# A change to a kernel

A Trainium2 kernel in raw Bass for eight cores. Each change is traced through the code before it is run; then its result is given, and at the end why.

## The inputs

From the reference program:

~~~python
kernel_name = 'mk_seq_preln_d1_jaxref_1024_e7882f'
def setup_inputs(seed: int = 0):
    np.random.seed(seed)
    _w = jnp.asarray
    def _L0_attn_setup():
        import jax, jax.numpy as jnp
        import numpy as np
        import math
        EMBED_DIM = 1024
        NUM_HEADS = 16
        NUM_KV_HEADS = 16
        DEPTH = 12
        HEAD_DIM = EMBED_DIM // NUM_HEADS // 2
        LAMBDA_INIT = 0.8 - 0.6 * math.exp(-0.3 * DEPTH)
        EPS = 1e-05
        THETA = 0.0001
        def rope(q):
            b, s, h, d = q.shape
            pos = jnp.arange(s, dtype=jnp.float32)[:, None]
            freq = 1.0 / THETA ** (2.0 * jnp.arange(d // 2, dtype=jnp.float32) / d)
            ang = pos * freq
            cos = jnp.cos(ang)[None, :, None, :].astype(q.dtype)
            sin = jnp.sin(ang)[None, :, None, :].astype(q.dtype)
            qr = q.reshape(b, s, h, d // 2, 2)
            q0, q1 = (qr[..., 0], qr[..., 1])
            out = jnp.stack([q0 * cos - q1 * sin, q0 * sin + q1 * cos], axis=-1)
            return out.reshape(q.shape)
        key = jax.random.key(seed)
        ks = jax.random.split(key, 10)
        d = EMBED_DIM
        sd = 1.0 / math.sqrt(d)
        return {'x': jax.random.normal(ks[0], (1, 2048, d), dtype=jnp.float32), 'Wq': jax.random.normal(ks[1], (d, d), dtype=jnp.float32) * sd, 'Wk': jax.random.normal(ks[2], (d, d), dtype=jnp.float32) * sd, 'Wv': jax.random.normal(ks[3], (d, d), dtype=jnp.float32) * sd, 'Wo': jax.random.normal(ks[4], (d, d), dtype=jnp.float32) * sd, 'lambda_q1': jax.random.normal(ks[5], (HEAD_DIM,), dtype=jnp.float32) * 0.1, 'lambda_k1': jax.random.normal(ks[6], (HEAD_DIM,), dtype=jnp.float32) * 0.1, 'lambda_q2': jax.random.normal(ks[7], (HEAD_DIM,), dtype=jnp.float32) * 0.1, 'lambda_k2': jax.random.normal(ks[8], (HEAD_DIM,), dtype=jnp.float32) * 0.1, 'subln_g': jnp.ones((2 * HEAD_DIM,), dtype=jnp.float32)}
    _L0_attn_in = _L0_attn_setup()
    def _L0_ffn_setup():
        import jax, jax.numpy as jnp
        import numpy as np
        B, S, D, E = (4, 4096, 1024, 8)
        key = jax.random.key(seed)
        ks = jax.random.split(key, 6)
        scale = 1.0 / np.sqrt(D)
        return {'tokens': jax.random.normal(ks[0], (B, S, D), dtype=jnp.float32), 'gate_w': jax.random.normal(ks[1], (D, E), dtype=jnp.float32) * scale, 'w0': jax.random.normal(ks[2], (D, D), dtype=jnp.float32) * scale, 'b0': jax.random.normal(ks[3], (D,), dtype=jnp.float32) * 0.01, 'w1': jax.random.normal(ks[4], (D, D), dtype=jnp.float32) * scale, 'b1': jax.random.normal(ks[5], (D,), dtype=jnp.float32) * 0.01}
    _L0_ffn_in = _L0_ffn_setup()
    _d = {
        "L0_attn_x": _L0_attn_in["x"],
        "L0_attn_Wq": _L0_attn_in["Wq"],
        "L0_attn_Wk": _L0_attn_in["Wk"],
        "L0_attn_Wv": _L0_attn_in["Wv"],
        "L0_attn_Wo": _L0_attn_in["Wo"],
        "L0_attn_lambda_q1": _L0_attn_in["lambda_q1"],
        "L0_attn_lambda_k1": _L0_attn_in["lambda_k1"],
        "L0_attn_lambda_q2": _L0_attn_in["lambda_q2"],
        "L0_attn_lambda_k2": _L0_attn_in["lambda_k2"],
        "L0_attn_subln_g": _L0_attn_in["subln_g"],
        "L0_ffn_gate_w": _L0_ffn_in["gate_w"],
        "L0_ffn_w0": _L0_ffn_in["w0"],
        "L0_ffn_b0": _L0_ffn_in["b0"],
        "L0_ffn_w1": _L0_ffn_in["w1"],
        "L0_ffn_b1": _L0_ffn_in["b1"],
    }
    _x0 = _d["L0_attn_x"]
    _d["L0_attn_x"] = jax.random.normal(jax.random.fold_in(jax.random.key(seed), 1), (4, 4096, 1024), dtype=_x0.dtype)
    del _x0
    return _d
~~~

## The kernel

This version passes the check below. Parts that the changes do not touch are left out, as marked.

~~~python
import numpy as np
import ml_dtypes
import concourse.bass as bass
import concourse.mybir as mybir
from concourse.bass_utils import run_bass_kernel_spmd
from contextlib import ExitStack
F32 = mybir.dt.float32
BF16 = mybir.dt.bfloat16
AF = mybir.ActivationFunctionType
ALU = mybir.AluOpType
AX = mybir.AxisListType
B, S, D = 4, 4096, 1024
QT = 2048
NT = 32
NCH = 8
LAMBDA_INIT = 0.8 - 0.6 * float(np.exp(-3.6))
EPS = 1e-5
SCALE = float(1.0 / np.sqrt(32.0))
NU = 32
US = 2 * NT
NTL = NU * US
RING = 12
GROUP = 8
XB = 8
BURSTS = tuple(range(3, US, 4))
NORM_STEP = 26
ROOT_STEPS = (22, 25)
class Count:
    def __init__(self):
        self.n = 0
    def up(self, by=1):
        self.n += by
        return self.n
def unit_order():
    order = [(p, qc) for p in range(4) for qc in range(3)]
    order += [(p, qc) for qc in range(2) for p in (4, 5)]
    order += [(p, qc) for qc in range(2) for p in (6, 7)]
    order += [(p, 2) for p in range(4, 8)]
    order += [(p, 3) for p in range(8)]
    return order
ORDER = unit_order()
FRESH = [u == 0 or ORDER[u][0] != ORDER[u - 1][0] for u in range(32)]
TAIL_AT = (19 * 8, 19 * 8 + 34, 19 * 8 + 68)
CHUNK_AT = {19: 0, 23: 1, 27: 2}
def unit(u):
    return ORDER[u]
def load_number(u):
    return sum(FRESH[:u + 1]) - 1
def last_unit(n):
    return max(u for u in range(NU) if load_number(u) == n)
def key_seq(u, m):
    return 2 * load_number(u) + m
def key_end(ks):
    return (2 * last_unit(ks // 2) + ks % 2 + 1) * NT
def value_seq(u):
    return load_number(u)
def value_end(vs):
    return (2 * last_unit(vs) + 2) * NT
def chunk_stored(qc, b, u):
    return 16 * sum(1 for v in range(u + 1) if ORDER[v][1] == qc and v % 2 == b)
def burst_of(ls):
    return (BURSTS.index(ls) // 2, BURSTS.index(ls) % 2) if ls in BURSTS else (None, None)
def norm_of(u):
    if u < 15 and u % 5 in (1, 2, 3):
        return (u // 5 + 1, u % 5 - 1)
    return None
def side_of(u, k):
    g = 8 * u + k
    if g < 120:
        q, s = g // 40 + 1, g % 40
        if s < 16:
            return (("k", q, s // 2, s % 2),)
        if s < 24:
            return (("q", q, (s - 16) // 2, s % 2),)
        return (("v", q, s - 24),)
    for c in range(3):
        if 0 <= g - TAIL_AT[c] < 34:
            return tail_of(c, g - TAIL_AT[c])
    return ()
def tail_slot(u, k):
    for c in range(3):
        if 0 <= 8 * u + k - TAIL_AT[c] < 34:
            return c, 8 * u + k - TAIL_AT[c]
    return None, None
def tail_of(c, s):
    if s < 8:
        return (("wo", c, s // 2, s % 2),)
    if 9 <= s < 15:
        pair = []
        for h in (2 * (s - 9), 2 * (s - 9) + 1):
            pair.append(("g", c, h // 3) if h % 3 == 2 else ("t", c, h // 3, h % 3))
        return tuple(pair)
    if 15 <= s < 23:
        return (("e", c, 0, (s - 15) // 2, (s - 15) % 2),)
    if 24 <= s < 32:
        return (("e", c, 1, (s - 24) // 2, (s - 24) % 2),)
    return ()
def part_of(labels, half):
    if len(labels) == 2:
        return labels[half], 0, NCH
    if len(labels) == 1:
        return labels[0], 4 * half, 4 * half + 4
    return None, 0, 0
def value_order():
    values, sums, k, g = [], [], 0, 0
    for i in range(NTL + US):
        u, ls = i // US, i % US
        slot, half = burst_of(ls)
        busy = u < NU and slot is not None and part_of(side_of(u, slot), half)[0]
        due, group = [], None
        if not busy and g < NTL // GROUP and i >= GROUP * g + GROUP + 1:
            group = g
            g += 1
        elif not busy:
            while k < NTL and k <= i - 2 and len(due) < 2:
                if k % NT == 0 and k > 0 and i < k + 4:
                    break
                due.append(k)
                k += 1
        values.append(due)
        sums.append(group)
    return values, sums
def use_numbers():
    use, rot = {}, {}
    def add(label):
        use[label] = len(use)
        if label[0] in "kq" and label[-1] == 1:
            rot[label[:3]] = len(rot)
    for t in range(NT + 4):
        c, part = t // 4 - 1, t % 4
        if c < 0:
            continue
        if part == 0:
            add(("k", 0, c, 0))
            add(("k", 0, c, 1))
        elif part == 1 and c < 4:
            add(("q", 0, c, 0))
            add(("q", 0, c, 1))
        elif part >= 2:
            add(("v", 0, 2 * c + part - 2))
        if c == 4 and part == 1:
            add(("n", 0, 0))
            add(("n", 0, 2))
    add(("n", 0, 1))
    first = len(use)
    for u in range(NU + 1):
        for ls in range(US):
            k, half = burst_of(ls)
            if ls == NORM_STEP and norm_of(u):
                add(("n",) + norm_of(u))
            if u < NU and k is not None:
                label, lo, hi = part_of(side_of(u, k), half)
                if label and lo == 0:
                    add(label)
    last = len(use)
    for s in range(34):
        for label in tail_of(3, s):
            add(label)
    return use, rot, first, last
USE, ROT, FIRST_MAIN, FIRST_END = use_numbers()
VALUES, SUMS = value_order()
def stored_all(kind, q, b):
    return 32 * sum(1 for k, r in ROT.items() if k[:2] == (kind, q) and r % 2 == b)
def square_set(q, ev):
    if q == 0:
        return ((0, None), (0, ("n", 0, 0)), (1, None))[ev]
    return ((0, ("n", 0, 1) if q == 1 else ("n", q - 1, 2)),
            (1, ("n", 0, 2) if q == 1 else ("n", q - 1, 1)),
            (0, ("n", q, 0)))[ev]
def build_program():
    nc = bass.Bass("TRN2", target_bir_lowering=False)
    def din(name, shape, dt=F32):
        return nc.dram_tensor(name, shape, dt, kind="ExternalInput").ap()
    def dint(name, shape, dt=BF16):
        return nc.dram_tensor(name, shape, dt, kind="Internal").ap()
    x_d = din("x", [S, D])
    wk_d = din("wk", [D, D])
    wq_d = din("wq", [D, D])
# ... lines 179 to 193 left out
    out_d = nc.dram_tensor("out", [QT, D], F32, kind="ExternalOutput").ap()
    K_s = dint("K_s", [4, 2, 128, S])
    Q_s = dint("Q_s", [4, 2, 128, QT])
    V_s = dint("V_s", [8, 128, NT * 128])
    M_s = dint("M_s", [4, 8, 512])
    attn_s = dint("attn_s", [D, QT])
    st = ExitStack()
    def sem(name):
        return st.enter_context(nc.semaphore(name))
    def sb(scope, name, shape, dt):
        return scope.enter_context(nc.sbuf_tensor(name, shape, dt))
    def ps(scope, name, shape, dt):
        return scope.enter_context(nc.psum_tensor(name, shape, dt))
# ... lines 207 to 241 left out
    s_satt = sem("s_satt")
    s_zb = sem("s_zb")
    s_xy = sem("s_xy")
    s_zf = sem("s_zf")
    s_cu = sem("s_cu")
    s_cl = sem("s_cl")
    s_cr = sem("s_cr")
    s_can = sem("s_can")
    s_ast = [[sem(f"s_ast{i}_{b}") for b in range(2)] for i in range(4)]
    s_w2 = sem("s_w2")
# ... lines 252 to 285 left out
    xvs.close()
    Vb = [sb(st, f"Vb{i}", [128, NT * 128], BF16) for i in range(2)]
    Qb = [[sb(st, f"Qb{i}_{m}", [128, 512], BF16) for m in range(2)] for i in range(3)]
    xs = sb(st, "xs", [128, 512], F32)
    asum = sb(st, "asum", [128, 512], F32)
    zt = sb(st, "zt", [128, 512], F32)
    zp = sb(st, "zp", [128, 16], F32)
    zr = sb(st, "zr", [64, 16], F32)
# ... lines 294 to 296 left out
    zi = sb(st, "zi", [128, 16], F32)
    zrep = zt
    hbs = ExitStack()
    hb = [sb(hbs, f"hb{i}", [128, D], BF16) for i in range(2)]
# ... lines 301 to 349 left out
    psY = ps(st, "psY", [128, 512], F32)
    psZ = ps(st, "psZ", [128, 512], F32)
    psP = ps(st, "psP", [128, 512], F32)
    pro = ExitStack()
# ... lines 354 to 362 left out
    PRO_BANKS = (psP, psX, psY, psZ, pr[0], pr[1])
    END_BANKS = (psP, pn[0], pn[1], pn[2], pn[3])
    def bank_of(label):
        k = USE[label]
        if k < FIRST_MAIN:
            return PRO_BANKS[k % 6]
        if k < FIRST_END:
            return psP
        return END_BANKS[(k - FIRST_END) % 5]
    def taken_before(label):
        k = USE[label]
        if k < FIRST_MAIN:
            return max(k - 5, 0)
        return k if k < FIRST_END else k - 4
    hT_v = hT.rearrange("p (c t) -> p c t", c=NCH)
    attn_v = attn_s.rearrange("(g p) t -> p g t", p=128)
    def sync_program(sp):
        def load_tile(t):
            if t >= XB:
                sp.wait_ge(s_h, t - XB + 1)
            sp.dma_start(out=xb[t % XB][:, :], in_=x_d[t * 128:(t + 1) * 128, :]
                         ).then_inc(s_xld[t % XB], 16)
# ... lines 385 to 416 left out
        def load_values(u):
            vs, p = value_seq(u), unit(u)[0]
            for i in range(2):
                sp.wait_ge(s_vst[p // 2][i], 128)
            if vs >= 2:
                sp.wait_ge(s_satt, value_end(vs - 2))
            sp.dma_start(out=Vb[vs % 2][:, :], in_=V_s[p, :, :]).then_inc(s_vld[vs % 2], 16)
        def load_queries(u):
# ... lines 425 to 429 left out
            if u >= 3:
                sp.wait_ge(s_smm, US * (u - 2))
            for m in range(2):
                for hd in range(2):
# ... lines 434 to 439 left out
        def load_shifts(u):
            p = unit(u)[0]
            q, b = p // 2, u % 3
            sp.wait_ge(s_mst, 16 * (q + 1))
            for m in range(2):
                for hd in range(2):
                    m8 = 4 * (p % 2) + 2 * hd + m
                    sp.dma_start(out=Qb[b][m][64 * hd + 32:64 * hd + 33, :],
                                 in_=M_s[q, m8:m8 + 1, :]).then_inc(s_qld[b], 16)
        def load_chunk(c):
            for b in range(2):
                sp.wait_ge(s_ast[c][b], chunk_stored(c, b, NU - 1))
            if c == 0:
                sp.wait_ge(s_w2, 16)
            else:
                sp.wait_ge(s_pu, USE[("wo", c - 1, 3, 1)] + 1)
            sp.dma_start(out=attT.rearrange("p (g t) -> p g t", g=NCH)[:, :, :],
                         in_=attn_v[:, :, c * 512:(c + 1) * 512]).then_inc(s_atl, 16)
            for t in range(4):
# ... lines 459 to 461 left out
                sp.dma_start(out=x1[t][:, :], in_=x_d[r:r + 128, :]).then_inc(s_x1l[t], 16)
        for u in range(NU):
            new = FRESH[u]
            if new:
# ... lines 466 to 477 left out
    def tensor_program(te):
        te.wait_ge(s_idb, 16)
        def open_use(label):
            if taken_before(label) > 0:
                te.wait_ge(s_pe, taken_before(label))
            return bank_of(label)
        def project(label, lo, hi):
            kind, q = label[0], label[1]
            bank = open_use(label) if lo == 0 else bank_of(label)
            if lo == 0:
                te.wait_ge({"k": s_wk, "q": s_wq, "v": s_wv}[kind], 16 * (q + 1))
            if kind == "v":
                for n in range(2 * lo, 2 * hi):
                    tl, cc = n // NCH, n % NCH
                    tok = cc * S + (2 * label[2] + tl) * 128
                    mm = te.matmul(bank.rearrange("p (r t c) -> p r t c", r=2, t=2)[:, :, tl, :],
                                   hT[:, tok:tok + 128],
                                   wv[:, cc * 256:cc * 256 + 256].rearrange("p (r c) -> p r c", r=2),
                                   start=(cc == 0), stop=(cc == NCH - 1), skip_group_check=True)
            else:
                c, e = label[2], label[3]
                w = wk if kind == "k" else wq
                for cc in range(lo, hi):
                    mm = te.matmul(bank[:, :], w[:, cc * 256 + e * 128:cc * 256 + e * 128 + 128],
                                   hT[:, cc * S + c * 512:cc * S + c * 512 + 512],
                                   start=(cc == 0), stop=(cc == NCH - 1), skip_group_check=True)
            if hi == NCH:
                mm.then_inc(s_pu, 1)
        def norms(q, ev):
            bank = open_use(("n", q, ev))
            sq = (sqA, sqB)[square_set(q, ev)[0]]
            c0 = 4 if ev == 1 else 0
            te.wait_ge(s_sqv, ROT[("q", q, 3) if ev == 2 else ("k", q, c0 + 3)] + 1)
            for j in range(4):
                mm = te.matmul(bank[32 * j:32 * j + 32, :], blk8[:, :], sq[j][:, :],
                               start=True, stop=True, tile_position=(0, 32 * j),
                               skip_group_check=True)
            mm.then_inc(s_pu, 1)
        for t in range(NT + 4):
            if t < NT:
                te.wait_ge(s_h, t + 1)
                if t >= 2:
# ... lines 520 to 542 left out
        def score_tile(i):
            u, m, j = i // US, i // NT % 2, i % NT
            p = i % 2
            ks = key_seq(u, m)
# ... lines 547 to 559 left out
        def value_tile(k):
            n, j = k // NT, k % NT
            vs, p0 = value_seq(n // 2), k % RING * 1024
            if j == 0:
                te.wait_ge(s_vld[vs % 2], 16 * (vs // 2 + 1))
                if n >= 1:
                    te.wait_ge(s_xy, n)
            te.wait_ge(s_se, k + 1)
            for kh, bank in ((0, psX), (1, psY)):
                r = 64 * kh
                for hd in range(2):
                    mm = te.matmul(bank[hd * 64:hd * 64 + 64, :],
                                   Vb[vs % 2][r:r + 64, j * 128 + hd * 64:j * 128 + hd * 64 + 64],
                                   pt[r:r + 64, p0 + hd * 512:p0 + hd * 512 + 512],
                                   start=(j == 0), stop=(j == NT - 1), tile_position=(r, hd * 64),
                                   skip_group_check=True)
            mm.then_inc(s_satt, 1)
        def sum_tiles(g):
            k = GROUP * g
            n, j = k // NT, k % NT
            if j == 0 and n >= 1:
                te.wait_ge(s_zf, n)
            te.wait_ge(s_se, k + GROUP)
            for q in range(GROUP):
                p0 = (k + q) % RING * 1024
                for hd in range(2):
                    c0 = 64 * (q % 2) + 32 * hd
                    mm = te.matmul(psZ[c0:c0 + 32, :], ones32[:, :],
                                   pt[:, p0 + hd * 512:p0 + hd * 512 + 512],
                                   start=(j == 0 and q < 2), stop=(j == NT - GROUP and q >= GROUP - 2),
                                   tile_position=(0, c0), skip_group_check=True)
            mm.then_inc(s_zb, 1)
        def out_proj(label, lo, hi):
            _, c, t, h = label
            bank = open_use(label) if lo == 0 else bank_of(label)
            if lo == 0:
                te.wait_ge(s_w2, 16 * 6)
                te.wait_ge(s_atl, 16 * (c + 1))
            for cc in range(lo, hi):
                mm = te.matmul(bank[:, :], attT[:, cc * 512 + t * 128:cc * 512 + t * 128 + 128],
                               wo[:, cc * D + h * 512:cc * D + h * 512 + 512],
                               start=(cc == 0), stop=(cc == NCH - 1), skip_group_check=True)
            if hi == NCH:
                mm.then_inc(s_pu, 1)
        def turn_h2(label, lo, hi):
            _, c, t, a = label
            bank = open_use(label) if lo == 0 else bank_of(label)
            if lo == 0:
                te.wait_ge(s_h2, 4 * c + t + 1)
            for j in range(lo // 2, hi // 2):
                f = (4 * a + j) * 128
                mm = te.transpose(bank[:, j * 128:j * 128 + 128], h2[t % 2][:, f:f + 128], identf[:, :])
            if hi == NCH:
                mm.then_inc(s_pu, 1)
        def gate(label, lo, hi):
            _, c, t = label
            bank = open_use(label) if lo == 0 else bank_of(label)
            if lo == 0:
                te.wait_ge(s_pe, USE[("t", c, t, 1)] + 1)
            for cc in range(lo, hi):
                mm = te.matmul(bank[:, 0:8], h2f[t % 2][:, cc * 128:cc * 128 + 128],
                               gwf[:, cc * 8:cc * 8 + 8], start=(cc == 0), stop=(cc == NCH - 1),
                               skip_group_check=True)
            if hi == NCH:
                mm.then_inc(s_pu, 1)
        def expert(label, lo, hi):
            _, c, e, t, h = label
            bank = open_use(label) if lo == 0 else bank_of(label)
            if lo == 0:
                te.wait_ge(s_h2t, 8 * c + 2 * t + 2)
            for cc in range(lo, hi):
                mm = te.matmul(bank[:, :], h2T[t][:, cc * 128:cc * 128 + 128],
                               wT[e][:, cc * D + h * 512:cc * D + h * 512 + 512],
                               start=(cc == 0), stop=(cc == NCH - 1), skip_group_check=True)
            if hi == NCH:
                mm.then_inc(s_pu, 1)
        def side(label, lo, hi):
            kind = label[0]
            if kind in "kqv":
                project(label, lo, hi)
            elif kind == "wo":
                out_proj(label, lo, hi)
            elif kind == "t":
                turn_h2(label, lo, hi)
            elif kind == "g":
                gate(label, lo, hi)
            else:
                expert(label, lo, hi)
        for i in range(NTL + US):
            u, ls = i // US, i % US
            if i < NTL:
                score_tile(i)
            if SUMS[i] is not None:
                sum_tiles(SUMS[i])
            for k in VALUES[i]:
                value_tile(k)
            if u < NU and ls == NORM_STEP and norm_of(u):
                norms(norm_of(u)[0], norm_of(u)[1])
            slot, half = burst_of(ls)
            if u < NU and slot is not None:
                label, lo, hi = part_of(side_of(u, slot), half)
                if label:
                    side(label, lo, hi)
        te.wait_ge(s_se, NTL)
        for s in range(34):
            for label in tail_of(3, s):
                side(label, 0, NCH)
    def vector_program(ve):
        dv = Count()
        def step(inst):
            inst.then_inc(s_dv, 1)
            ve.wait_ge(s_dv, dv.up())
        ve.memset(ones8[:, :], 1.0)
        def lambda_products():
            ve.wait_ge(s_cst, 80)
            ve.tensor_scalar(gg[:, :], gvec[:, :], float(1.0 - LAMBDA_INIT), None, op0=ALU.mult)
            ve.tensor_tensor(lamp[:, 0:32], lamv[:, 0:32], lamv[:, 32:64], op=ALU.mult)
            step(ve.tensor_tensor(lamp[:, 32:64], lamv[:, 64:96], lamv[:, 96:128], op=ALU.mult))
            ve.reduce_sum(lamr[:, 0:1], lamp[:, 0:32], axis=AX.X)
            ve.reduce_sum(lamr[:, 1:2], lamp[:, 32:64], axis=AX.X).then_inc(s_lam, 1)
        def lambda_weight():
            ve.wait_ge(s_lam, 2)
            step(ve.tensor_tensor(lamr[:, 4:5], lamr[:, 2:3], lamr[:, 3:4], op=ALU.subtract))
            step(ve.tensor_scalar(lamneg[:, :], lamr[:, 4:5], float(LAMBDA_INIT), -1.0, op0=ALU.add,
                                  op1=ALU.mult))
        def stats(t):
            a, o = t % XB, 2 * (t % XB)
            b0 = 12 * (t % 2)
            ve.wait_ge(s_xld[a], 16 * (t // XB + 1))
            ve.bn_stats(bst[:, b0:b0 + 6], xb[a][:, 0:512])
            step(ve.bn_stats(bst[:, b0 + 6:b0 + 12], xb[a][:, 512:1024]))
            step(ve.bn_aggr(mv[:, o:o + 2], bst[:, b0:b0 + 12]))
            ve.tensor_scalar(rsp[:, a:a + 1], mv[:, o + 1:o + 2], float(EPS), None, op0=ALU.add
                             ).then_inc(s_var, 1)
        def shift(t):
            a, o = t % XB, 2 * (t % XB)
            ve.wait_ge(s_rstd, t + 1)
            ve.tensor_scalar(rsp[:, 16 + a:17 + a], mv[:, o:o + 1], rsp[:, 8 + a:9 + a], -1.0,
                             op0=ALU.mult, op1=ALU.mult).then_inc(s_nmr, 1)
        def rotate(label):
# ... lines 700 to 708 left out
            if e == 0:
                ve.tensor_tensor(tec[:, :], bank[:, :], cs, op=ALU.mult)
                ve.tensor_tensor(tes[:, :], bank[:, :], sn, op=ALU.mult).then_inc(s_pe, 1)
            else:
                ve.tensor_tensor(tos[:, :], bank[:, :], sn, op=ALU.mult)
                ve.tensor_tensor(toc[:, :], bank[:, :], cs, op=ALU.mult).then_inc(s_pe, 1)
        def keep_values(label):
            _, q, vt = label
            ve.wait_ge(s_pu, USE[label] + 1)
            if vt >= 2:
                ve.wait_ge(s_vst[q][vt % 2], 16 * (vt // 2))
            elif q >= 1:
                ve.wait_ge(s_vst[q - 1][vt % 2], 128)
            ve.tensor_copy(vst[vt % 2][:, :], bank_of(label)[:, :]).then_inc(s_pe, 1)
        def largest(q, ev):
            label = ("n", q, ev)
            ve.wait_ge(s_pu, USE[label] + 1)
            ve.reduce_max(red[:, :], bank_of(label)[:, :], axis=AX.X).then_inc(s_pe, 1)
            ve.wait_ge(s_pe, USE[label] + 1)
            for j in range(4):
                i = ve.tensor_copy(mx[:, 4 * ev + j:4 * ev + j + 1], red[32 * j:32 * j + 32, :])
            step(i)
        def shift_product():
            ve.reduce_max(mx[:, 12:13], mx[:, 0:8], axis=AX.X)
            step(ve.reduce_max(mx[:, 13:14], mx[:, 8:12], axis=AX.X))
            ve.tensor_tensor(mx[:, 14:15], mx[:, 12:13], mx[:, 13:14], op=ALU.mult).then_inc(s_mp, 1)
        def shift_row(q):
            ve.wait_ge(s_ms, q + 1)
            if q >= 1:
                ve.wait_ge(s_mst, 16 * q)
            ve.tensor_scalar(mrow[:, :], ones8[:, :], mx[0:8, 15:16], -1.0, op0=ALU.mult,
                             op1=ALU.mult).then_inc(s_mr, 1)
        for t in range(3):
            stats(t)
        shift(0)
        for t in range(NT + 5):
            if t + 1 < NT:
                shift(t + 1)
            if t + 3 < NT:
                stats(t + 3)
            if t == 3:
                lambda_products()
            if t == 6:
                lambda_weight()
            c, part = (t - 1) // 4 - 1, (t - 1) % 4
            if c < 0:
                continue
            if part == 0:
                rotate(("k", 0, c, 0))
                rotate(("k", 0, c, 1))
            elif part == 1 and c < 4:
                rotate(("q", 0, c, 0))
                rotate(("q", 0, c, 1))
            elif part >= 2:
                keep_values(("v", 0, 2 * c + part - 2))
            if c == 4 and part == 1:
                largest(0, 0)
                largest(0, 2)
        largest(0, 1)
        shift_product()
        shift_row(0)
        def take_group(n):
            ve.wait_ge(s_satt, (n + 1) * NT)
            step(ve.tensor_copy(xs[:, :], psX[:, :]))
            ve.tensor_tensor(asum[:, :], xs[:, :], psY[:, :], op=ALU.add).then_inc(s_xy, 1)
            ve.wait_ge(s_zb, (n + 1) * NT // GROUP)
            ve.transpose(zt[:, :], psZ[:, :]).then_inc(s_zf, 1)
            ve.wait_ge(s_zf, n + 1)
        def invert():
            zt3 = zt.rearrange("p (b r) -> p b r", r=32)
            step(ve.tensor_tensor(zr[0:64, :], zt3[0:64, :, 0], zt3[64:128, :, 0], op=ALU.add))
            step(ve.reciprocal(zr[0:64, :], zr[0:64, :]))
            for part in range(4):
                h0 = 32 * (part // 2)
                i = ve.tensor_copy(zq[32 * part:32 * part + 32, :], zr[h0:h0 + 32, :])
            step(i)
        def spread(small):
            step(ve.transpose(zrep.rearrange("p (b r) -> p b r", r=32)[:, :, :],
                              small[:, :].unsqueeze(2).to_broadcast([128, 16, 32])))
        def first_map(u):
            ve.wait_ge(s_xy, 2 * u + 1)
            step(ve.tensor_tensor(t1[u % 2][:, :], asum[:, :], zrep[:, :], op=ALU.mult))
        def second_map(u):
            ve.wait_ge(s_xy, 2 * u + 2)
            step(ve.tensor_tensor(xs[:, :], asum[:, :], zrep[:, :], op=ALU.mult))
            step(ve.scalar_tensor_tensor(t1[u % 2][:, :], xs[:, :], lamneg[:, 0:1], t1[u % 2][:, :],
                                         op0=ALU.mult, op1=ALU.add))
        def turn_squares(u):
            step(ve.tensor_tensor(xs[:, :], t1[u % 2][:, :], t1[u % 2][:, :], op=ALU.mult))
            step(ve.transpose(zt[:, :], xs[:, :]))
        def mean_square():
            step(ve.reduce_sum(zp[:, :], zt.rearrange("p (b r) -> p b r", r=32)[:, :, :], axis=AX.X))
            for g in range(4):
                h0 = 64 * (g // 2)
                step(ve.tensor_tensor(zm[32 * g:32 * g + 32, :], zp[h0:h0 + 32, :],
                                      zp[h0 + 32:h0 + 64, :], op=ALU.add))
            ve.tensor_scalar(zm[:, :], zm[:, :], 1.0 / 64, float(EPS), op0=ALU.mult, op1=ALU.add
                             ).then_inc(s_cu, 1)
        def finish_unit(u):
            ve.wait_ge(s_cr, u + 1)
            spread(zi)
            if u >= 2:
                p, qc = unit(u - 2)
                ve.wait_ge(s_ast[qc][u % 2], chunk_stored(qc, u % 2, u - 2))
            ve.scalar_tensor_tensor(anbuf[u % 2][:, :], t1[u % 2][:, :], gg[:, 0:1], zrep[:, :],
                                    op0=ALU.mult, op1=ALU.mult).then_inc(s_can, 1)
        def add_residual(label):
            _, c, t, h = label
            ve.wait_ge(s_pu, USE[label] + 1)
            ve.wait_ge(s_x1l[t], 16 * (c + 1))
            ve.tensor_tensor(x1[t][:, h * 512:h * 512 + 512], bank_of(label)[:, :],
                             x1[t][:, h * 512:h * 512 + 512], op=ALU.add).then_inc(s_pe, 1)
        def keep_turned(label):
            _, c, t, a = label
            ve.wait_ge(s_pu, USE[label] + 1)
            if 4 * c + t >= 2:
                ve.wait_ge(s_h2t, 2 * (4 * c + t - 2) + a + 1)
            ve.tensor_copy(h2f[t % 2][:, a * 512:a * 512 + 512], bank_of(label)[:, :]
                           ).then_inc(s_pe, 1)
        def keep_logits(label):
            _, c, t = label
            ve.wait_ge(s_pu, USE[label] + 1)
            ve.tensor_copy(lg[:, 8 * t:8 * t + 8], bank_of(label)[:, 0:8]).then_inc(s_pe, 1)
        def keep_expert(label):
            _, c, e, t, h = label
            ve.wait_ge(s_pu, USE[label] + 1)
            if e == 0 and c >= 1 and h == 0:
                ve.wait_ge(s_out[t], 16 * c)
            if e == 1:
                ve.wait_ge(s_y, 8 * c + t + 1)
            ve.tensor_tensor(zb[t][:, h * 512:h * 512 + 512], bank_of(label)[:, :],
                             bbc[e][:, h * 512:h * 512 + 512], op=ALU.add).then_inc(s_pe, 1)
        def take(label):
            kind = label[0]
            if kind in "kq":
                rotate(label)
            elif kind == "v":
                keep_values(label)
            elif kind == "wo":
                add_residual(label)
            elif kind == "t":
                keep_turned(label)
            elif kind == "g":
                keep_logits(label)
            else:
                keep_expert(label)
        def stats2(c, t):
            ve.wait_ge(s_pe, USE[("wo", c, t, 1)] + 1)
            ve.bn_stats(bst[:, 0:6], x1[t][:, 0:512])
            step(ve.bn_stats(bst[:, 6:12], x1[t][:, 512:1024]))
            step(ve.bn_aggr(mv[:, 2 * t:2 * t + 2], bst[:, 0:12]))
            if t == 3:
                ve.tensor_scalar(rst[:, 0:4], mv[:, 0:8].rearrange("p (t k) -> p t k", k=2)[:, :, 1],
                                 float(EPS), None, op0=ALU.add).then_inc(s_v2, 1)
        def normalize2(c, t):
            ve.wait_ge(s_r2, c + 1)
            if 4 * c + t >= 2:
                ct = (c, t - 2) if t >= 2 else (c - 1, t + 2)
                ve.wait_ge(s_pu, USE[("t", ct[0], ct[1], 1)] + 1)
            ve.tensor_scalar(h2[t % 2][:, :], x1[t][:, :], mv[:, 2 * t:2 * t + 1], rst[:, 4 + t:5 + t],
                             op0=ALU.subtract, op1=ALU.mult).then_inc(s_h2, 1)
        def first_choice(c):
# ... lines 871 to 879 left out
            step(ve.scalar_tensor_tensor(lgm[:, :], lgm[:, :], -1e30, lg[:, :], op0=ALU.mult,
                                         op1=ALU.add))
            lgm3 = lgm.rearrange("p (t e) -> p t e", e=8)
            step(ve.reduce_max(gs[:, 8:12], lgm3, axis=AX.X))
# ... lines 884 to 886 left out
        def gate_factors(c):
            ve.wait_ge(s_ge, 2 * c + 2)
            step(ve.reduce_sum(gs[:, 20:24], lgd.rearrange("p (t e) -> p t e", e=8)[:, :, :], axis=AX.X))
            step(ve.reciprocal(gs[:, 24:28], gs[:, 20:24]))
            ve.tensor_tensor(gs[:, 32:36], gs[:, 4:8], gs[:, 24:28], op=ALU.mult)
            step(ve.tensor_tensor(gs[:, 28:32], gs[:, 12:16], gs[:, 40:44], op=ALU.mult))
            step(ve.tensor_tensor(gs[:, 36:40], gs[:, 28:32], gs[:, 24:28], op=ALU.mult))
        def add_expert(c, e, t):
            ve.wait_ge(s_sil, 8 * c + 4 * e + t + 1)
            dst = (x1[t], zb[t])[e]
            ve.scalar_tensor_tensor(dst[:, :], zb[t][:, :], gs[:, 32 + 4 * e + t:33 + 4 * e + t],
                                    x1[t][:, :], op0=ALU.mult, op1=ALU.add).then_inc(s_y, 1)
        def after(c, s):
            if s < 8 and s % 2 == 1:
                stats2(c, s // 2)
            if s == 8:
                normalize2(c, 0)
                normalize2(c, 1)
            if s in (9, 11):
                normalize2(c, (s - 5) // 2)
            if s == 15:
                first_choice(c)
            if s == 18:
                gate_factors(c)
            if s in (23, 32):
                for t in range(4):
                    add_expert(c, (s - 23) // 9, t)
        for i in range(NTL + US):
            u, ls = i // US, i % US
            if ls == 1 and u >= 1:
                take_group(2 * u - 1)
            if ls == 33 and u < NU:
                take_group(2 * u)
            slot, half = burst_of(ls)
            if u < NU and slot is not None:
                label, lo, hi = part_of(side_of(u, slot), half)
                if label and hi == NCH:
                    take(label)
                if half == 1 and tail_slot(u, slot)[0] is not None:
                    after(*tail_slot(u, slot))
            if (ls == 8 and u >= 1) or (ls == 40 and u < NU):
                invert()
                spread(zq)
            if ls == 9 and u >= 1:
                second_map(u - 1)
            if ls == 10 and u >= 1:
                turn_squares(u - 1)
            if ls == 16 and u >= 1:
                mean_square()
            if ls == 41 and u < NU:
                first_map(u)
            if u < NU and ls == NORM_STEP and norm_of(u):
                largest(norm_of(u)[0], norm_of(u)[1])
                if norm_of(u)[1] == 2:
                    shift_product()
            if ls == 28 and u >= 1:
                finish_unit(u - 1)
            if ls == 31 and u < NU and norm_of(u) and norm_of(u)[1] == 2:
                shift_row(norm_of(u)[0])
        for s in range(34):
            for label in tail_of(3, s):
                take(label)
            after(3, s)
    def scalar_program(sc):
        def lambda_exps():
            sc.wait_ge(s_lam, 1)
            sc.activation(lamr[:, 2:3], lamr[:, 0:1], AF.Exp)
            sc.activation(lamr[:, 3:4], lamr[:, 1:2], AF.Exp).then_inc(s_lam, 1)
        def rstd(t):
            a = t % XB
            sc.wait_ge(s_var, t + 1)
            sc.activation(rsp[:, 24 + a:25 + a], rsp[:, a:a + 1], AF.Ln).then_inc(s_lnl, 1)
            sc.wait_ge(s_lnl, t + 1)
            sc.activation(rsp[:, 8 + a:9 + a], rsp[:, 24 + a:25 + a], AF.Exp, scale=-0.5
                          ).then_inc(s_rstd, 1)
        def normalize(t):
            a, b = t % XB, t % 2
            sc.wait_ge(s_nmr, t + 1)
            if t >= 2:
                sc.wait_ge(s_tr, t - 1)
            sc.activation(hb[b][:, :], xb[a][:, :], AF.Identity, bias=rsp[:, 16 + a:17 + a],
                          scale=rsp[:, 8 + a:9 + a]).then_inc(s_h, 1)
        def keep_turned(t):
            sc.wait_ge(s_tr, t + 1)
            sc.copy(hT_v[:, :, t * 128:(t + 1) * 128],
                    trb[t % 2].rearrange("p (c f) -> p c f", c=NCH)[:, :, :]).then_inc(s_ht, 1)
        rstd(0)
        rstd(1)
        for t in range(NT):
            normalize(t)
            if t >= 1:
                keep_turned(t - 1)
            if t + 2 < NT:
                rstd(t + 2)
            if t == 5:
                lambda_exps()
        keep_turned(NT - 1)
        def shift_root(q):
            sc.wait_ge(s_mp, q + 1)
            sc.activation(mx[:, 14:15], mx[:, 14:15], AF.Ln).then_inc(s_ml, 1)
            sc.wait_ge(s_ml, q + 1)
            sc.activation(mx[:, 15:16], mx[:, 14:15], AF.Exp, scale=0.5).then_inc(s_ms, 1)
        def root_log(u):
            sc.wait_ge(s_cu, u + 1)
            sc.activation(zl[:, :], zm[:, :], AF.Ln).then_inc(s_cl, 1)
        def inverse_root(u):
            sc.wait_ge(s_cl, u + 1)
            sc.activation(zi[:, :], zl[:, :], AF.Exp, scale=-0.5).then_inc(s_cr, 1)
        def rstd2(c):
            sc.wait_ge(s_v2, c + 1)
            sc.activation(rst[:, 8:12], rst[:, 0:4], AF.Ln).then_inc(s_l2, 1)
            sc.wait_ge(s_l2, c + 1)
            sc.activation(rst[:, 4:8], rst[:, 8:12], AF.Exp, scale=-0.5).then_inc(s_r2, 1)
        def gate_exp(c):
            sc.wait_ge(s_g1, c + 1)
            sc.activation(lgd[:, :], lgd[:, :], AF.Exp).then_inc(s_ge, 1)
            sc.wait_ge(s_g2, c + 1)
            sc.activation(gs[:, 40:44], gs[:, 16:20], AF.Exp).then_inc(s_ge, 1)
        def silu(c, e, t):
            sc.wait_ge(s_pe, USE[("e", c, e, t, 1)] + 1)
            sc.activation(zb[t][:, :], zb[t][:, :], AF.Silu).then_inc(s_sil, 1)
        def between(c, s):
            if s == 8:
                rstd2(c)
            if s == 16:
                gate_exp(c)
            if s in (23, 32):
                for t in range(4):
                    silu(c, (s - 23) // 9, t)
        shift_root(0)
        sc.wait_ge(s_pe, FIRST_MAIN)
        for i in range(NTL + US):
            u, ls = i // US, i % US
            p, r = i % 2, i % RING
            if i < NTL:
                sc.wait_ge(s_smm, i + 1)
                if i >= RING and (i - RING) % GROUP == 0:
                    sc.wait_ge(s_zb, (i - RING) // GROUP + 1)
                    sc.wait_ge(s_satt, i - RING + GROUP)
                sc.activation(pt[:, r * 1024:r * 1024 + 1024], psS[:, p * 1024:p * 1024 + 1024],
                              AF.Exp, scale=SCALE).then_inc(s_se, 1)
            if ls == ROOT_STEPS[0] and u >= 1:
                root_log(u - 1)
            if ls == ROOT_STEPS[1] and u >= 1:
                inverse_root(u - 1)
            if ls == 29 and u < NU and norm_of(u) and norm_of(u)[1] == 2:
                shift_root(norm_of(u)[0])
            slot, half = burst_of(ls)
            if u < NU and half == 0 and tail_slot(u, slot)[0] is not None:
                between(*tail_slot(u, slot))
        for s in range(34):
            between(3, s)
    def gpsimd_program(gp):
        def load_weight(kind, q):
            dst, src, done = {"k": (wk, wk_d, s_wk), "q": (wq, wq_d, s_wq), "v": (wv, wv_d, s_wv)}[kind]
            if q >= 1:
                last = {"k": ("k", q - 1, 7, 1), "q": ("q", q - 1, 3, 1), "v": ("v", q - 1, 15)}
                gp.wait_ge(s_pu, USE[last[kind]] + 1)
            gp.dma_start(out=dst.rearrange("p (c f) -> p c f", c=NCH)[:, :, :],
                         in_=src.rearrange("(c p) f -> p c f", p=128)[:, :, q * 256:q * 256 + 256]
                         ).then_inc(done, 16)
        for kind in "kqv":
            load_weight(kind, 0)
        for b in range(3):
            gp.memset(Kb[b][:, :], 1.0)
            for m in range(2):
                i = gp.memset(Qb[b][m][:, :], 0.0)
        i.then_inc(s_kz, 1)
        stored = [None, None]
        def rotate(kind, q, c):
            r = ROT[(kind, q, c)]
            b = r % 2
            done = (s_kst if kind == "k" else s_qst)[q][b]
            gp.wait_ge(s_pe, USE[(kind, q, c, 1)] + 1)
            if stored[b] is not None:
                gp.wait_ge(stored[b][0], stored[b][1])
            gp.tensor_tensor(Est[b][:, :], tec[:, :], tos[:, :], op=ALU.subtract).then_inc(s_re, 1)
            gp.tensor_tensor(Ost[b][:, :], tes[:, :], toc[:, :], op=ALU.add).then_inc(s_rt, 1)
            gp.wait_ge(s_re, r + 1)
            gp.wait_ge(s_rt, r + 1)
            dram = K_s if kind == "k" else Q_s
            for e, src in ((0, Est[b]), (1, Ost[b])):
                gp.dma_start(out=dram[q, e, :, c * 512:c * 512 + 512], in_=src[:, :]
                             ).then_inc(done, 16)
            n = stored[b][1] if stored[b] is not None and stored[b][0] is done else 0
            stored[b] = (done, n + 32)
            ev = 2 if kind == "q" else c // 4
            if c % 4 == 0 and square_set(q, ev)[1]:
                gp.wait_ge(s_pu, USE[square_set(q, ev)[1]] + 1)
# ... lines 1076 to 1078 left out
            gp.wait_ge(s_sqt, r + 1)
            gp.tensor_tensor(sq[:, :], sqe[:, :], sqo[:, :], op=ALU.add).then_inc(s_sqv, 1)
            gp.wait_ge(s_sqv, r + 1)
        def store_values(q, vt):
            b = vt % 2
            gp.wait_ge(s_pe, USE[("v", q, vt)] + 1)
            gp.dma_start(out=V_s.rearrange("r p f -> p r f")[:, 2 * q:2 * q + 2, vt * 256:vt * 256 + 256],
                         in_=vst[b].rearrange("p (r f) -> p r f", r=2)[:, :, :]
                         ).then_inc(s_vst[q][b], 16)
        def store_row(q):
            gp.wait_ge(s_mr, q + 1)
            gp.dma_start(out=M_s[q, :, :], in_=mrow[:, :]).then_inc(s_mst, 16)
# ... lines 1091 to 1099 left out
        def store_unit(u):
            p, qc = unit(u)
            gp.wait_ge(s_can, u + 1)
            gp.dma_start(out=attn_s[p * 128:(p + 1) * 128, qc * 512:qc * 512 + 512],
                         in_=anbuf[u % 2][:, :]).then_inc(s_ast[qc][u % 2], 16)
# ... lines 1105 to 1118 left out
        def cast_turned(c, t, a):
            gp.wait_ge(s_pe, USE[("t", c, t, a)] + 1)
            if c >= 1 and a == 0:
                gp.wait_ge(s_pu, USE[("e", c - 1, 1, t, 1)] + 1)
            gp.tensor_copy(h2T[t][:, a * 512:a * 512 + 512], h2f[t % 2][:, a * 512:a * 512 + 512]
                           ).then_inc(s_h2t, 1)
        def store_out(c, t):
            r = c * 512 + t * 128
            gp.wait_ge(s_y, 8 * c + 4 + t + 1)
            gp.dma_start(out=out_d[r:r + 128, :], in_=zb[t][:, :]).then_inc(s_out[t], 16)
        for u in range(NU + 1):
            for slot in range(8):
                for label in side_of(u, slot) if u < NU else ():
                    if label[0] in "kq" and label[3] == 1:
                        rotate(label[0], label[1], label[2])
                    if label[0] == "v":
                        store_values(label[1], label[2])
                    if label[0] == "t":
                        cast_turned(label[1], label[2], label[3])
                if slot == 3 and u >= 1:
                    store_unit(u - 1)
                if slot == 4 and u < NU and norm_of(u) and norm_of(u)[1] == 2:
                    store_row(norm_of(u)[0])
                c, s = tail_slot(u, slot)
                if s == 33:
                    for t in range(4):
# ... lines 1145 to 1156 left out
        def _(sync):
            sync_program(sync)
        @block.tensor
        def _(tensor):
            tensor_program(tensor)
        @block.vector
        def _(vector):
            vector_program(vector)
        @block.scalar
        def _(scalar):
            scalar_program(scalar)
        @block.gpsimd
        def _(gpsimd):
            gpsimd_program(gpsimd)
    st.close()
    return nc
def _rope_tables():
    d = 32
    e = (2.0 * np.arange(d // 2, dtype=np.float32) / np.float32(d)).astype(np.float32)
    freq = (np.float32(1.0) / (np.float32(0.0001) ** e)).astype(np.float32)
    pos = np.arange(S, dtype=np.float32)[:, None]
    ang = (pos * freq[None, :]).astype(np.float32)
    return np.cos(ang).astype(np.float32), np.sin(ang).astype(np.float32)
def _quads(w):
    v = w.reshape(D, 4, 8, 16, 2).transpose(0, 1, 4, 2, 3)
    return np.ascontiguousarray(v.reshape(D, D))
_NC_CACHE = {}
def kernel(L0_attn_x, L0_attn_Wq, L0_attn_Wk, L0_attn_Wv, L0_attn_Wo,
           L0_attn_lambda_q1, L0_attn_lambda_k1, L0_attn_lambda_q2, L0_attn_lambda_k2,
           L0_attn_subln_g, L0_ffn_gate_w, L0_ffn_w0, L0_ffn_b0, L0_ffn_w1, L0_ffn_b1):
    def f32(a):
        return np.ascontiguousarray(np.asarray(a, dtype=np.float32))
# ... lines 1189 to 1193 left out
    shared = {
# ... lines 1195 to 1198 left out
        "gvec": np.tile(f32(L0_attn_subln_g), 2).reshape(128, 1), "lamv": lamv,
        "identb": ident.astype(ml_dtypes.bfloat16), "identf": ident,
        "ones32": np.ones((128, 32), dtype=np.float32).astype(ml_dtypes.bfloat16),
        "blk8": np.tile(np.kron(np.eye(8, dtype=np.float32), np.ones((16, 1), dtype=np.float32)),
                        (1, 4)).astype(ml_dtypes.bfloat16),
    }
    if "nc" not in _NC_CACHE:
        _NC_CACHE["nc"] = build_program()
    nc = _NC_CACHE["nc"]
    in_maps = []
    for core in range(8):
# ... lines 1210 to 1214 left out
        m["cosT"] = np.ascontiguousarray(np.tile(cosT[order].T, (8, 1))).astype(ml_dtypes.bfloat16)
        m["sinT"] = np.ascontiguousarray(np.tile(sinT[order].T, (8, 1))).astype(ml_dtypes.bfloat16)
# ... lines 1217 to 1219 left out
    for core in range(8):
# ... lines 1221 to 1224 left out
~~~

## The check

Each version is built for the chip and then run in the instruction-level simulator with its race detector on. The run must end, and the outputs must be finite and agree with the reference within bounds. A version can fail by a data race, a semaphore race, a deadlock, NaN or inf, wrong values, a read of memory that it has not written, or a refusal by the build. The simulator fills memory that was never written with NaN and refuses most reads of bytes that still belong to an earlier tile.

## Change 1, to the kernel above

~~~diff
--- before.py
+++ after.py
@@ -20,11 +20,12 @@
 US = 2 * NT
 NTL = NU * US
 RING = 12
-GROUP = 8
+GROUP = 4
 XB = 8
-BURSTS = tuple(range(3, US, 4))
-NORM_STEP = 26
-ROOT_STEPS = (22, 25)
+BURSTS = (2, 4, 7)
+CUTS = (0, 3, 6, NCH)
+NORM_STEP = 25
+ROOT_STEPS = (18, 21)
 class Count:
     def __init__(self):
         self.n = 0
@@ -58,8 +59,6 @@
     return (2 * last_unit(vs) + 2) * NT
 def chunk_stored(qc, b, u):
     return 16 * sum(1 for v in range(u + 1) if ORDER[v][1] == qc and v % 2 == b)
-def burst_of(ls):
-    return (BURSTS.index(ls) // 2, BURSTS.index(ls) % 2) if ls in BURSTS else (None, None)
 def norm_of(u):
     if u < 15 and u % 5 in (1, 2, 3):
         return (u // 5 + 1, u % 5 - 1)
@@ -77,6 +76,10 @@
         if 0 <= g - TAIL_AT[c] < 34:
             return tail_of(c, g - TAIL_AT[c])
     return ()
+def burst_of(u, ls):
+    slot, r = ls // 8, ls % 8
+    places = (3, 4, 7) if slot == 3 and norm_of(u) else BURSTS
+    return (slot, places.index(r)) if u < NU and r in places else (None, None)
 def tail_slot(u, k):
     for c in range(3):
         if 0 <= 8 * u + k - TAIL_AT[c] < 34:
@@ -95,25 +98,32 @@
     if 24 <= s < 32:
         return (("e", c, 1, (s - 24) // 2, (s - 24) % 2),)
     return ()
-def part_of(labels, half):
+def part_of(u, ls):
+    slot, b = burst_of(u, ls)
+    labels = side_of(u, slot) if slot is not None else ()
+    if len(labels) == 1:
+        return labels[0], CUTS[b], CUTS[b + 1]
     if len(labels) == 2:
-        return labels[half], 0, NCH
-    if len(labels) == 1:
-        return labels[0], 4 * half, 4 * half + 4
+        c, s = tail_slot(u, slot)
+        n = 3 * (s - 9) + b
+        if n < 16:
+            t, n = n // 4, n % 4
+            if n < 2:
+                return ("t", c, t, n), 0, NCH
+            return ("g", c, t), 4 * n - 8, 4 * n - 4
     return None, 0, 0
 def value_order():
     values, sums, k, g = [], [], 0, 0
     for i in range(NTL + US):
         u, ls = i // US, i % US
-        slot, half = burst_of(ls)
-        busy = u < NU and slot is not None and part_of(side_of(u, slot), half)[0]
+        busy = part_of(u, ls)[0]
         due, group = [], None
         if not busy and g < NTL // GROUP and i >= GROUP * g + GROUP + 1:
             group = g
             g += 1
         elif not busy:
-            while k < NTL and k <= i - 2 and len(due) < 2:
-                if k % NT == 0 and k > 0 and i < k + 4:
+            while k < NTL and k <= i - 2 and len(due) < 3:
+                if k % NT == 0 and k > 0 and i < k + 6:
                     break
                 due.append(k)
                 k += 1
@@ -145,13 +155,11 @@
     first = len(use)
     for u in range(NU + 1):
         for ls in range(US):
-            k, half = burst_of(ls)
             if ls == NORM_STEP and norm_of(u):
                 add(("n",) + norm_of(u))
-            if u < NU and k is not None:
-                label, lo, hi = part_of(side_of(u, k), half)
-                if label and lo == 0:
-                    add(label)
+            label, lo, hi = part_of(u, ls)
+            if label and lo == 0:
+                add(label)
     last = len(use)
     for s in range(34):
         for label in tail_of(3, s):
@@ -655,11 +663,9 @@
                 value_tile(k)
             if u < NU and ls == NORM_STEP and norm_of(u):
                 norms(norm_of(u)[0], norm_of(u)[1])
-            slot, half = burst_of(ls)
-            if u < NU and slot is not None:
-                label, lo, hi = part_of(side_of(u, slot), half)
-                if label:
-                    side(label, lo, hi)
+            label, lo, hi = part_of(u, ls)
+            if label:
+                side(label, lo, hi)
         te.wait_ge(s_se, NTL)
         for s in range(34):
             for label in tail_of(3, s):
@@ -767,13 +773,16 @@
         largest(0, 1)
         shift_product()
         shift_row(0)
-        def take_group(n):
+        def take_sums(n):
+            if n % 2 == 0 and n >= 2:
+                ve.wait_ge(s_can, n // 2)
+            ve.wait_ge(s_zb, (n + 1) * NT // GROUP)
+            ve.transpose(zt[:, :], psZ[:, :]).then_inc(s_zf, 1)
+            ve.wait_ge(s_zf, n + 1)
+        def take_values(n):
             ve.wait_ge(s_satt, (n + 1) * NT)
             step(ve.tensor_copy(xs[:, :], psX[:, :]))
             ve.tensor_tensor(asum[:, :], xs[:, :], psY[:, :], op=ALU.add).then_inc(s_xy, 1)
-            ve.wait_ge(s_zb, (n + 1) * NT // GROUP)
-            ve.transpose(zt[:, :], psZ[:, :]).then_inc(s_zf, 1)
-            ve.wait_ge(s_zf, n + 1)
         def invert():
             zt3 = zt.rearrange("p (b r) -> p b r", r=32)
             step(ve.tensor_tensor(zr[0:64, :], zt3[0:64, :, 0], zt3[64:128, :, 0], op=ALU.add))
@@ -914,32 +923,33 @@
         for i in range(NTL + US):
             u, ls = i // US, i % US
             if ls == 1 and u >= 1:
-                take_group(2 * u - 1)
+                take_sums(2 * u - 1)
             if ls == 33 and u < NU:
-                take_group(2 * u)
-            slot, half = burst_of(ls)
-            if u < NU and slot is not None:
-                label, lo, hi = part_of(side_of(u, slot), half)
-                if label and hi == NCH:
-                    take(label)
-                if half == 1 and tail_slot(u, slot)[0] is not None:
-                    after(*tail_slot(u, slot))
-            if (ls == 8 and u >= 1) or (ls == 40 and u < NU):
+                take_sums(2 * u)
+            if ls == 3 and u >= 1:
+                take_values(2 * u - 1)
+            if ls == 35 and u < NU:
+                take_values(2 * u)
+            if (ls == 3 and u >= 1) or (ls == 35 and u < NU):
                 invert()
                 spread(zq)
-            if ls == 9 and u >= 1:
+            label, lo, hi = part_of(u, ls)
+            if label and hi == NCH:
+                take(label)
+            slot, b = burst_of(u, ls)
+            if b == 2 and tail_slot(u, slot)[0] is not None:
+                after(*tail_slot(u, slot))
+            if ls == 8 and u >= 1:
                 second_map(u - 1)
-            if ls == 10 and u >= 1:
                 turn_squares(u - 1)
-            if ls == 16 and u >= 1:
                 mean_square()
-            if ls == 41 and u < NU:
+            if ls == 40 and u < NU:
                 first_map(u)
             if u < NU and ls == NORM_STEP and norm_of(u):
                 largest(norm_of(u)[0], norm_of(u)[1])
                 if norm_of(u)[1] == 2:
                     shift_product()
-            if ls == 28 and u >= 1:
+            if ls == 27 and u >= 1:
                 finish_unit(u - 1)
             if ls == 31 and u < NU and norm_of(u) and norm_of(u)[1] == 2:
                 shift_row(norm_of(u)[0])
@@ -1031,8 +1041,8 @@
                 inverse_root(u - 1)
             if ls == 29 and u < NU and norm_of(u) and norm_of(u)[1] == 2:
                 shift_root(norm_of(u)[0])
-            slot, half = burst_of(ls)
-            if u < NU and half == 0 and tail_slot(u, slot)[0] is not None:
+            slot, b = burst_of(u, ls)
+            if b == 1 and tail_slot(u, slot)[0] is not None:
                 between(*tail_slot(u, slot))
         for s in range(34):
             between(3, s)
~~~

### Trace

1. The diff in order.
 - Constants: GROUP 8→4; bursts at residues 2, 4, 7 of each 8-step slot; CUTS 0/3/6/8; NORM_STEP 25; ROOT_STEPS 18/21.
 - `burst_of(u, ls)`: slot 3 of a norm unit uses residues 3, 4, 7.
 - `part_of(u, ls)`: three parts per single label. The `t`/`g` pairs become 16 bursts over s=9..14 (psP).
 - `value_order`: up to three tiles a step, and the boundary delay goes to 6.
 - `use_numbers`, `tensor_program`: new calls.
 - `take_group` splits into `take_sums` (psZ, zt, s_zb, s_zf, new s_can wait) and `take_values` (psX, psY, xs, asum, s_satt, s_xy).
 - Vector steps move: sums 1/33, values and invert 3/35, maps 8/40, finish 27. Scalar `between` moves to b==1.

2. Ring reuse. Exp i waits `s_zb >= (i-12)//4+1` and `s_satt >= i-12+4` at every fourth i. At i=12 that is s_zb≥1 and s_satt≥4, so tiles 0..3 are consumed before exps 12..15 reuse slots 0..3. At i=2044 it is s_zb≥509 and s_satt≥2036, covering tiles 2032..2035. Both waits cover the four slots written before the next wait.

3. Can the schedule keep up with the ring? In a busy period i=8a+r the free residues are 0, 1, 3, 5, 6. Sums need i≥4g+5, so they fall on r=1 (g=2a-1) and r=5 (g=2a). Residues 0, 3, 6 carry values: capacity 9 against 8 new tiles.
 - Boundary at tile 32: i=32 gives 29, 30; i=35 gives 31 and stops, since 35<38; i=38 gives 32..34; i=40, 35..37; i=43, 38..40; i=46, 41..43; i=48, 44..46. It has caught up.
 - Taking a double-buffered psS as the p=i%2 index suggests, score i needs exp i-2, hence values through i-11 issued earlier. At i=42 that is 31; 37 is done. At i=46 it is 35; 40 is done.
 - Norm slot (free 0, 1, 2, 5, 6): r=2 takes 8a-1 and 8a, r=6 takes 8a+1..8a+3, and the next r=0 takes 8a+4..8a+6. It is level again before the boundary at 32.
 No ring stall closes into a cycle on these numbers; the score waits themselves are left out.

4. `sum_tiles` with four tiles. c0 takes 0, 32, 64, 96. `start=(j == 0 and q < 2)` opens each quadrant once, and q=2,3 accumulate. Stop falls at j=28, q≥2. The Trainium skill's PSUM page makes the clear per bank and written quadrant, so the four strips do not clear one another. Eight groups per n match `(n + 1) * NT // GROUP`.

5. Does `take_sums` wait for a sum not yet issued? At ls=1, n=2u-1 needs group 16u-1, issued at 64u+1. At ls=33 group 16u+7 is issued at 64u+33. The next group, at ls 5 or 37, waits s_zf from that transpose. The last group, 511, goes at 2049, which is u=32, ls=1. `take_values` at ls 3/35 needs tile 31 of its map, issued at residue 3 or earlier. The following map starts at least 6 steps in and waits `s_xy >= n`. psX, psY and psZ are therefore released before reuse, with no cycle.

6. zt is also zrep: is anything alive when it is overwritten? At ls 33 the last reader is `finish_unit(u-1)`, whose anbuf operation increments s_can to u without a step. `ve.wait_ge(s_can, n // 2)` with n=2u waits exactly u. At ls 1 the last reader is `first_map(u-1)`, stepped. From 1 to 3 and 33 to 35 only label takes run, and the printed ones do not write zt; the opening lines of `rotate` are left out. `invert` reads zt after `wait_ge(s_zf, n + 1)`, and its zt read is stepped before spread overwrites it. At ls 8 second_map's reads are stepped before turn_squares writes zt; mean_square's reduce is stepped. This closes on printed waits.

7. xs and asum. `take_values` writes xs after turn_squares' stepped reads, and asum after the stepped map reads. Its unstepped add is waited on by s_xy in first_map and second_map before xs or asum is touched. The invert between touches only zt, zr and zq.

8. psP numbering. Does USE order equal take order? Norm goes at ls 25, after slot 2's label is taken at 23; slot 3's label opens at 27 because places become (3, 4, 7). Every other single label opens at r=2 and is taken at r=7. `use_numbers` adds norm first, then labels with lo==0: the same order. Taken-before waits are thus met by earlier vector steps.

9. CUTS with the kinds. k/q/wo/expert run cc 0..2, 3..5, 6..7. v runs n 0..5, 6..11, 12..15; tl=1 starts at n=8 only after tl=0 finished, so clearing bits loses nothing. Scores, sums and values use other banks between bursts.

10. Tail pairs. n=0..15 gives t a0, t a1, gate 0..4, gate 4..8 per tile; n=16, 17 are empty.
 - t=2 opens at s=11 b=2; normalize2(c,2) is at the end of s=9. t=3 opens at s=13; normalize2(c,3) ends s=11 and needs ("t",c,1,1), issued at n=5 (s=10).
 - Gate waits s_pe of t a1, taken by Vector one burst earlier.
 - keep_turned for t=2 waits casts of t=0, issued by GpSimd at s=9. Could `store_unit` block those? For c=0, s=9 is slot 1 of u=20; for c=1 it is slot 3 of u=24, where casts precede store_unit and finish_unit is at ls 27; for c=2, slot 5 of u=28. None waits on a later cast.
 - h2f overwrite: the new take waits s_pu beyond the older gate on the in-order PE, and s_h2t for the cast.
 - Gate 3 ends at s=14 b=0, before first_choice at s=15.

11. Scalar. root_log at ls 18 waits s_cu from ls 8; inverse_root at 21 precedes finish at 27. `between` at r=4 comes before `after` at r=7 of the same slot: rstd2 needs s=7's stats; silu needs slot 22 or 31 taken. shift_root at 29 follows shift_product at 25, and shift_row is at 31.

12. Norm at 25: ev 0 needs k rotations through c=3, s=7, the unit before; ev 1 s=15; ev 2 s=23, each a whole slot group earlier. GpSimd reaches them before that unit's store_unit.

13. Names: at u=NU, `burst_of` gives None and `part_of` returns no label, so no index fails. No old two-argument call or `take_group` remains in printed code. Buffers are unchanged, so there is no space question.

14. Weighing: no fault was found. The riskiest access is the earlier psZ transpose into zt at ls 33 over zrep, closed by `ve.wait_ge(s_can, n // 2)`. Next is the tight value schedule, closed by the counts in step 3. Remaining doubt lies in the unprinted parts of score_tile and rotate. The forecast is a pass.

Verdict before the run: it passes the check (chance of passing: 83 in 100).

### Result

The version passed the check. It also gave the right result on a Trainium2 chip.

## Why change 1 passed

A near version failed with a data race:

~~~text
RaceCondition: Single-core race (core 0)
WRITE(zt) without proper synchronization with prior op READ(zt) which is DVE instruction #311, but this WRITE is only synchronized with DVE instructions through #310.
Prior Instruction I-30946 : DVE TensorScalarPtr out=[dt.bfloat16@anbuf0_set:[[512, 128], [1, 512]]] in=[dt.float32@t1_0_set:[[512, 128], [1, 512]], dt.float32@gg_s_set:[[1, 128], [1, 1]], dt.float32@zt_set:[[512, 128], [1, 512]]] op0=AluOpType.mult reverse0=False op1=AluOpType.mult reverse1=False apply_transpose=False is_tensor_scalar_addr=False is_scalar_tensor_tensor=True is_tensor_tensor_scan=False negate_second_output=False  update:S[s_can]++1
[cut]
~~~

From that version to this one:

~~~diff
--- before.py
+++ after.py
@@ -775,4 +775,6 @@
         shift_row(0)
         def take_sums(n):
+            if n % 2 == 0 and n >= 2:
+                ve.wait_ge(s_can, n // 2)
             ve.wait_ge(s_zb, (n + 1) * NT // GROUP)
             ve.transpose(zt[:, :], psZ[:, :]).then_inc(s_zf, 1)
~~~

The weakest place is zt. The code sets `zrep = zt`, and the last operation of `finish_unit` reads zrep into `anbuf` with `.then_inc(s_can, 1)` and no `step`. The next Vector write of zt is the transpose in `take_sums(2 * u)`, six steps later, at 33 after 27. Between them the printed code has label takes, `shift_row` and, in a tail slot, `after`. `after` can hold a `step` (`stats2` has two), but it runs only from unit 19 on; in the units before that, no printed line between the two has a `step`.

In the earlier kernel, `take_group` ran `step(ve.tensor_copy(xs[:, :], psX[:, :]))` before that transpose, so a wait on a later Vector instruction covered the read. The split moved that step into `take_values`, after the transpose.

The near version lacks only `ve.wait_ge(s_can, n // 2)`. Its message names READ(zt) by DVE #311, the operation on `anbuf0` with `update:S[s_can]++1`, and a WRITE(zt) synchronized only through #310. The writer is not printed. In the printed code this transpose is the first write of zt after that read, and the wait on s_zf behind it covers the later writes.

With n = 2u the wait asks for u, the value that `finish_unit(u - 1)` gives. Odd n needs none, because `first_map` is stepped.

The deciding rule comes from the message: the race detector does not take queue order on Vector to order a write after an earlier read. The Vector engine page shows stale same-engine reads after writes, not this direction.

The trace in hindsight. The forecast was right. Step 6 decided it: it found the unstepped reader in `finish_unit`, recounted s_can as u against `n // 2` with n = 2u, and named the very line that the near version lacks.

Step 3 took psS as double buffered from the p = i % 2 index, and the score waits are left out. Step 6 left the opening lines of `rotate` open, and step 12 leans on rotation lines only partly printed. The pass settles the first two doubts for the simulator, and the right result on a Trainium2 chip shows that the run completes there.

To carry over. When a block of Vector work is split or reordered, check whether a `step` that moved was also the wait covering an earlier unstepped read of a buffer under its other name, and find a wait on that reader's own semaphore or on a later Vector instruction, or an explicit drain, before the new first write.
